# A change to a kernel

A Trainium2 kernel in Tile for eight cores. Each change is traced through the code before it is run; then its result is given, and at the end why.

## The inputs

From the reference program:

~~~python
kernel_name = 'mk_early_fusion_d1_tok_img768_r4_66c0dc'
~~~

The reference program's inputs, by name, type and shape, before any split over the cores:

~~~text
x: bfloat16 [16, 3, 128, 128]
txt: bfloat16 [16, 32, 192]
L0_tok_conv_w: bfloat16 [192, 3, 16, 16]
L0_tok_conv_b: bfloat16 [192]
L0_tok_wq: bfloat16 [192, 192]
L0_tok_bq: bfloat16 [192]
L0_tok_wk: bfloat16 [192, 192]
L0_tok_bk: bfloat16 [192]
L0_tok_wv: bfloat16 [192, 192]
L0_tok_bv: bfloat16 [192]
L0_tok_wo: bfloat16 [192, 192]
L0_tok_bo: bfloat16 [192]
L0_attn_W_in: bfloat16 [192, 768]
L0_attn_conv_w: bfloat16 [4, 1, 384]
L0_attn_conv_b: bfloat16 [384]
L0_attn_W_x: bfloat16 [384, 80]
L0_attn_W_dt: bfloat16 [48, 384]
L0_attn_b_dt: bfloat16 [384]
L0_attn_A_log: bfloat16 [384, 16]
L0_attn_D_param: bfloat16 [384]
L0_attn_W_out: bfloat16 [384, 192]
L0_ffn_w_in: bfloat16 [1024, 192]
L0_ffn_g_in: bfloat16 [192]
L0_ffn_w_out: bfloat16 [192, 512]
L0_ffn_g_out: bfloat16 [512]
~~~

## The kernel

This version passes the check below.

~~~python
import numpy as np
import ml_dtypes
from concourse import mybir
_C8 = ("core_a", "core_b", "hbm")
BF = mybir.dt.bfloat16
F16 = mybir.dt.float16
F32 = mybir.dt.float32
AF = mybir.ActivationFunctionType
ALU = mybir.AluOpType
AX = mybir.AxisListType
LN_EPS = 1e-5
RMS_EPS = 1e-6
Q_EPS = 1e-5
ROUND_M = 12582912.0
A_LOG_MAX = 78.0
NEG_LN_EPS = 27.631021115928547
def input_shard_spec():
    return {
        "x": (_C8, None, None, None),
        "txt": (_C8, None, None),
    }
def bc(ap, axis, n):
    a = ap.unsqueeze(axis)
    sh = list(a.shape)
    sh[axis] = n
    return a.broadcast_to(sh)
def _consts():
    p = np.arange(128)
    ident = (p[:, None] == p[None, :]).astype(np.float32)
    m32 = np.zeros((128, 32), np.float32)
    m32[:96] = ((p[:96, None] % 32) == p[None, :32])
    uinc = np.zeros((128, 96), np.float32)
    uinc[:96] = (p[:96, None] <= p[None, :96])
    return np.concatenate([ident, m32, uinc], axis=1).astype(ml_dtypes.bfloat16)
def kernel(tc, ins, outs):
    nc = tc.nc
    V, S, G, T, SY = nc.vector, nc.scalar, nc.gpsimd, nc.tensor, nc.sync
    out = outs[0]
    cst_d = nc.inline_tensor(_consts(), name="cst_tab")
    from contextlib import ExitStack
    with ExitStack() as es:
        W = es.enter_context(tc.sbuf_pool(name="w", bufs=1))
        R2 = es.enter_context(tc.sbuf_pool(name="r2", bufs=2))
        P = es.enter_context(tc.psum_pool(name="ps", bufs=1))
        def bank(shape, dt=F32):
            return P.tile(shape, dt, name="pS", tag="pS", bufs=3)
        def bank2(shape, dt=F32):
            return P.tile(shape, dt, name="pC", tag="pC", bufs=2)
        def ybank(shape, dt=F32):
            return P.tile(shape, dt, name="pY", tag="pY", bufs=1)
        def wt(name, shape, dt=BF):
            return W.tile(shape, dt, name=name)
        def warm(n, rhs, alloc=ybank):
            wp = alloc([128, 512])
            for _ in range(n):
                T.matmul(wp[:], rhs[:, 0:128], rhs[:, 0:512], start=True, stop=True)
        sched = ExitStack()
        sched.enter_context(tc.manual_schedule())
        Wdt = wt("Wdt", [96, 384])
        Vbd_f = wt("warmw", [128, 512])
        V.memset(Vbd_f[:], 0.0)
        V.memset(Wdt[:], 0.0)
        xin = wt("xin", [96, 1024])
        SY.dma_start(out=xin[:], in_=ins["x"].rearrange("b c (r y) w -> (b c r) (y w)", y=8))
        cst = wt("cst", [128, 256])
        SY.dma_start(out=cst[:], in_=cst_d[:, :])
        ident = cst[:, 0:128]
        m32 = cst[0:96, 128:160]
        uinc = cst[0:96, 160:256]
        cw = wt("cw", [96, 2, 768])
        SY.dma_start(out=cw[:], in_=ins["L0_tok_conv_w"].rearrange("(t p) c y x -> p t (c y x)", p=96))
        wnat = wt("wnat", [96, 4, 2, 192])
        for i, k in enumerate(("wq", "wk", "wv", "wo")):
            SY.dma_start(out=wnat[:, i], in_=ins["L0_tok_" + k].rearrange("(t p) i -> p t i", p=96))
        Win = wt("Win", [96, 2, 768])
        SY.dma_start(out=Win[:], in_=ins["L0_attn_W_in"].rearrange("(t p) o -> p t o", p=96))
        cwb = wt("cwb", [96, 4, 384])
        SY.dma_start(out=cwb[:], in_=ins["L0_attn_conv_w"].rearrange("k u d -> (u k) d").partition_broadcast(96))
        Wx = wt("Wx", [128, 3, 80])
        SY.dma_start(out=Wx[:], in_=ins["L0_attn_W_x"].rearrange("(t p) o -> p t o", p=128))
        SY.dma_start(out=Wdt[0:48, :], in_=ins["L0_attn_W_dt"][:, :])
        SY.dma_start(out=Wdt[48:49, :], in_=ins["L0_attn_b_dt"].rearrange("(o d) -> o d", o=1))
        Dv = wt("Dv", [128, 3])
        SY.dma_start(out=Dv[:], in_=ins["L0_attn_D_param"].rearrange("(t p) -> p t", p=128))
        fin = wt("fin", [128, 8, 192])
        SY.dma_start(out=fin[:], in_=ins["L0_ffn_w_in"].rearrange("(p t) i -> p t i", p=128))
        fout = wt("fout", [96, 2, 512])
        SY.dma_start(out=fout[:], in_=ins["L0_ffn_w_out"].rearrange("(t p) i -> p t i", p=96))
        Wout = wt("Wout", [128, 3, 192])
        SY.dma_start(out=Wout[:], in_=ins["L0_attn_W_out"].rearrange("(t p) o -> p t o", p=128))
        gin = wt("gin", [96, 192])
        SY.dma_start(out=gin[:], in_=ins["L0_ffn_g_in"][:].partition_broadcast(96))
        gout = wt("gout", [96, 512])
        SY.dma_start(out=gout[:], in_=ins["L0_ffn_g_out"][:].partition_broadcast(96))
        wqT = wt("wqT", [97, 2, 12, 32])
        wkT = wt("wkT", [97, 2, 12, 32])
        wvT = wt("wvT", [97, 2, 192])
        woT = wt("woT", [97, 2, 192])
        V.memset(wqT[:], 0.0)
        V.memset(wkT[:], 0.0)
        cb = wt("cb", [96, 2])
        G.dma_start(out=cb[:], in_=ins["L0_tok_conv_b"].rearrange("(t p) -> p t", p=96))
        alog = wt("alog", [96, 12, 16])
        G.dma_start(out=wqT[96:97, 0, :, 0:16], in_=ins["L0_tok_bq"].rearrange("(o h d) -> o h d", o=1, d=16))
        G.dma_start(out=wkT[96:97, 0, :, 0:16], in_=ins["L0_tok_bk"].rearrange("(o h d) -> o h d", o=1, d=16))
        G.dma_start(out=wvT[96:97, 0, :], in_=ins["L0_tok_bv"].rearrange("(o i) -> o i", o=1))
        G.dma_start(out=woT[96:97, 0, :], in_=ins["L0_tok_bo"].rearrange("(o i) -> o i", o=1))
        for g in range(3):
            G.dma_start(out=alog[32 * g:32 * g + 32], in_=ins["L0_attn_A_log"].rearrange("(k d) n -> d k n", d=32))
        alT = wt("alT", [128, 3, 16])
        G.dma_start(out=alT[:], in_=ins["L0_attn_A_log"].rearrange("(t p) n -> p t n", p=128))
        H = wt("H", [96, 2, 192], F32)
        txt = wt("txt", [96, 2, 192])
        G.dma_start(out=txt[64:96], in_=ins["txt"].rearrange("b l e -> l b e"))
        W4 = wt("W4", [97, 4, 2, 384])
        G.dma_start(out=W4[96:97, 3, 0, :], in_=ins["L0_attn_conv_b"].rearrange("(o d) -> o d", o=1))
        tT = wt("tT", [97, 2, 128])
        aoT = wt("aoT", [97, 2, 128])
        V.memset(tT[96:97, 0, :], 1.0)
        V.memset(aoT[96:97, 0, :], 1.0)
        Vbd = wt("Vbd", [128, 2, 2, 3, 128])
        V.memset(Vbd[:], 0.0)
        ones = wt("ones", [128, 128], F32)
        V.memset(ones[:], 1.0)
        mhalf = wt("mhalf", [128, 2], F32)
        V.memset(mhalf[:], -0.5)
        mone = wt("mone", [128, 1], F32)
        V.memset(mone[:], -1.0)
        half = wt("half", [128, 1], F32)
        V.memset(half[:], 0.5)
        sgb = wt("sgb", [128, 1], F32)
        V.memset(sgb[:], -NEG_LN_EPS)
        uexc = wt("uexc", [96, 96], F32)
        G.affine_select(out=uexc[:], in_=ones[0:96, 0:96], pattern=[[-1, 96]], compare_op=ALU.is_gt, fill=0.0, base=0, channel_multiplier=1)
        xnT = wt("xnT", [97, 2, 2, 99])
        G.memset(xnT[:, :, :, 0:3], 0.0)
        G.memset(xnT[96:97, 0, :, 3:99], 1.0)
        dtrT = wt("dtrT", [96, 192])
        G.memset(dtrT[:], 1.0)
        warm(6, Vbd_f)
        xt_ps = bank([128, 8, 96], BF)
        xp = wt("xp", [96, 8, 8, 16])
        xin4 = xin.rearrange("p (y w x) -> p w y x", y=8, w=8)
        V.tensor_copy(out=xp[:, 0:4], in_=xin4[:, 0:4])
        V.tensor_copy(out=xp[:, 4:8], in_=xin4[:, 4:8])
        for w in range(8):
            T.transpose(xt_ps[:, w, :], xp[:, w].rearrange("p y x -> p (y x)"), ident[0:96, 0:96])
        XT = wt("XT", [128, 8, 96])
        V.tensor_copy(out=XT[:, 0:4], in_=xt_ps[:, 0:4])
        S.copy(out=XT[:, 4:8], in_=xt_ps[:, 4:8])
        WcT = wt("WcT", [128, 6, 192])
        for hf in range(2):
            cps = bank2([128, 3, 2, 96], BF)
            cv = cps
            for kk in range(3):
                k = hf * 3 + kk
                for t in range(2):
                    T.transpose(cv[:, kk, t, :], cw[:, t, 128 * k:128 * k + 128], ident[0:96, 0:96])
            (S.copy if hf else V.tensor_copy)(out=WcT[:, 3 * hf:3 * hf + 3, :], in_=cps.rearrange("p k t e -> p k (t e)"))
        def watt(i, wT):
            wps = bank([96, 2, 192], BF)
            for ti in range(2):
                for to in range(2):
                    T.transpose(wps[:, ti, 96 * to:96 * to + 96], wnat[:, i, to, 96 * ti:96 * ti + 96], ident[0:96, 0:96])
            if i < 2:
                dst, src = wT[0:96, :, :, 0:16], wps.rearrange("p k (h d) -> p k h d", d=16)
            else:
                dst, src = wT[0:96], wps[:]
            (S.copy if i % 2 else V.tensor_copy)(out=dst, in_=src)
        watt(0, wqT)
        watt(1, wkT)
        XTv = XT.rearrange("p w (b c h f) -> p c f b h w", b=2, c=3, h=8)
        t_pss = [bank2([96, 128]), bank2([96, 128])]
        for t in range(2):
            for k in range(6):
                T.matmul(t_pss[t].rearrange("p (b h w) -> p b h w", b=2, h=8), WcT[:, k, 96 * t:96 * t + 96], XTv[:, k // 2, k % 2], start=k == 0, stop=k == 5)
        V.tensor_scalar(out=tT[0:96, 0], in0=t_pss[0][:], scalar1=cb[:, 0:1], scalar2=None, op0=ALU.add)
        S.activation(out=tT[0:96, 1], in_=t_pss[1][:], func=AF.Identity, bias=cb[:, 1:2])
        watt(2, wvT)
        watt(3, woT)
        qT = wt("qT", [128, 3, 128])
        kT = wt("kT", [128, 3, 128])
        for wT, dst, eng in ((wqT, qT, 0), (wkT, kT, 1)):
            qps = bank([128, 3, 128])
            wv_ = wT.rearrange("p k h d -> p k (h d)")
            for t in range(3):
                T.matmul(qps[:, t], wv_[0:97, 0, 128 * t:128 * t + 128], tT[0:97, 0], start=True, stop=False)
                T.matmul(qps[:, t], wv_[0:96, 1, 128 * t:128 * t + 128], tT[0:96, 1], start=False, stop=True)
            (V.tensor_copy if eng else S.copy)(out=dst[:], in_=qps[:])
        def w4(k):
            V.tensor_tensor(out=W4[0:96, k], in0=Win[:, :, 0:384], in1=bc(cwb[:, k], 1, 2), op=ALU.mult)
        w4(0)
        Abd = wt("Abd", [96, 12, 16, 32])
        def abd(q, eng=G):
            eng.tensor_tensor(out=Abd[:, q], in0=bc(Asp[:, 16 * q:16 * q + 16], 2, 32), in1=bc(m32, 1, 16), op=ALU.mult)
        Ae = wt("Ae", [96, 192], F32)
        Asp = wt("Asp", [96, 192])
        Ap = wt("Ap", [128, 3, 16], F32)
        G.tensor_scalar(out=Ae[:], in0=alog.rearrange("p k n -> p (k n)"), scalar1=A_LOG_MAX, scalar2=None, op0=ALU.min)
        vps = bank([128, 2, 192])
        for b in range(2):
            for u in range(2):
                o = vps[64 * u:64 * u + 64, b]
                T.matmul(o, tT[0:97, 0, 64 * b:64 * b + 64], wvT[0:97, 0], start=True, stop=False, tile_position=(0, 64 * u))
                T.matmul(o, tT[0:96, 1, 64 * b:64 * b + 64], wvT[0:96, 1], start=False, stop=True, tile_position=(0, 64 * u))
        sc = [bank2([128, 2, 512]), bank2([128, 2, 512])]
        for h4 in range(4):
            for t in range(3):
                for b in range(2):
                    T.matmul(sc[h4 // 2][64 * b:64 * b + 64, h4 % 2, 64 * t:64 * t + 64],
                             qT[32 * h4:32 * h4 + 16, t, 64 * b:64 * b + 64],
                             kT[32 * h4:32 * h4 + 16, t, 64 * b:64 * b + 64], start=True, stop=True,
                             tile_position=(32 * h4, 64 * b))
        for u in range(2):
            src = vps[64 * u:64 * u + 64].rearrange("p b (j z) -> p b j z", z=32)[:, :, :, 16 * u:16 * u + 16]
            dst = Vbd[64 * u:64 * u + 64].rearrange("p b t c z -> p b (t c) z")[:, :, :, 16 * u:16 * u + 16]
            S.copy(out=dst, in_=src)
        A = wt("A", [128, 12, 64])
        Av = A.rearrange("p (t h) m -> p h t m", h=4)
        rsf = wt("rsf", [128, 12], F32)
        rse = wt("rse", [128, 12, 16])
        rsv = rsf.rearrange("p (t h) -> p h t", h=4)
        AT = wt("AT", [128, 6, 128])
        S.activation(out=Ae[:], in_=Ae[:], func=AF.Exp)
        G.tensor_copy(out=Asp[:], in_=Ae[:])
        G.tensor_tensor(out=Asp[64:96], in0=Ae[64:96], in1=Asp[64:96], op=ALU.subtract)
        abd(0)
        abd(1)
        G.tensor_copy(out=H[64:96], in_=txt[64:96])
        G.tensor_scalar(out=Ap[:], in0=alT[:], scalar1=A_LOG_MAX, scalar2=None, op0=ALU.min)
        for q in range(2, 5):
            abd(q)
        for g in range(2):
            scv = sc[g][:, :, 0:192].rearrange("p i (t m) -> p i t m", m=64)
            mx = R2.tile([128, 2, 3], F32, name="mx")
            V.tensor_reduce(out=mx[:], in_=scv, axis=AX.X, op=ALU.max)
            sub = R2.tile([128, 2, 3, 64], F32, name="sub")
            V.tensor_tensor(out=sub[:], in0=scv, in1=bc(mx[:], 3, 64), op=ALU.subtract)
            S.activation(out=Av[:, 2 * g:2 * g + 2], in_=sub[:], func=AF.Exp, scale=0.25)
        warm(7, Vbd_f)
        for g in range(2):
            tp = bank([128, 3, 128], BF)
            for t in range(3):
                T.transpose(tp[:, t], A[:, 4 * t + 2 * g:4 * t + 2 * g + 2].rearrange("p h m -> p (h m)"), ident)
            ATv = AT.rearrange("p (t g) n -> p g t n", g=2)
            S.copy(out=ATv[:, g], in_=tp[:])
            warm(3, Vbd_f)
            V.tensor_reduce(out=rsv[:, 2 * g:2 * g + 2], in_=Av[:, 2 * g:2 * g + 2], axis=AX.X, op=ALU.add)
        V.reciprocal(out=rsf[:], in_=rsf[:])
        V.tensor_copy(out=rse[:], in_=bc(rsf[:], 2, 16))
        rps = bank([96, 2, 128])
        for t in range(2):
            T.matmul(rps[:, t], rse[:, 6 * t:6 * t + 6].rearrange("p h d -> p (h d)"), ident, start=True, stop=True)
        rsT = wt("rsT", [96, 2, 128], F32)
        S.copy(out=rsT[:], in_=rps[:])
        aps = ybank([96, 2, 128])
        for t in range(2):
            for b in range(2):
                vg = Vbd[:, b, t].rearrange("p c z -> p (c z)")
                for c in range(3):
                    T.matmul(aps[:, t, 64 * b:64 * b + 64], vg[:, 96 * c:96 * c + 96], AT[:, 3 * t + c, 64 * b:64 * b + 64], start=c == 0, stop=c == 2)
        V.tensor_tensor(out=aoT[0:96], in0=aps[:], in1=rsT[:], op=ALU.mult)
        S.activation(out=Ap[:], in_=Ap[:], func=AF.Exp)
        w4(1)
        w4(2)
        warm(2, Vbd_f)
        hps = [bank([64, 192]), bank([64, 192])]
        for b in range(2):
            T.matmul(hps[b][:], aoT[0:97, 0, 64 * b:64 * b + 64], woT[0:97, 0], start=True, stop=False)
            T.matmul(hps[b][:], aoT[0:96, 1, 64 * b:64 * b + 64], woT[0:96, 1], start=False, stop=True)
        V.tensor_copy(out=H[0:64, 0], in_=hps[0][:])
        S.copy(out=H[0:64, 1], in_=hps[1][:])
        S.preload_act_table(AF.Silu)
        mv = wt("mv", [96, 2, 2], F32)
        for b in range(2):
            st = R2.tile([96, 6], F32, name="st")
            V.bn_stats(out=st[:], in_=H[:, b])
            V.bn_aggr(out=mv[:, b], in_=st[:])
        ve = wt("ve", [96, 2], F32)
        V.tensor_scalar(out=ve[:], in0=mv[:, :, 1], scalar1=LN_EPS, scalar2=None, op0=ALU.add)
        rstd = wt("rstd", [96, 2], F32)
        G.tensor_tensor(out=rstd[:], in0=ve[:], in1=mhalf[0:96], op=ALU.pow)
        for q in range(5, 10):
            abd(q)
        asum = {}
        def absum(nm, src, np_):
            a_ = wt("as_" + nm, [np_, 1], F32)
            jk = R2.tile([np_, src.shape[1] * src.shape[2]], BF, name="u1", bufs=1)
            S.activation(out=jk[:], in_=src.rearrange("p a b -> p (a b)"), func=AF.Abs, accum_out=a_[:])
            asum[nm] = a_
        absum("in", fin, 128)
        w4(3)
        warm(10, Vbd_f)
        xn = wt("xn", [96, 2, 192])
        xps = bank([96, 2, 2, 96], BF)
        for b in range(2):
            V.tensor_scalar(out=xn[:, b], in0=H[:, b], scalar1=mv[:, b, 0:1], scalar2=rstd[:, b:b + 1], op0=ALU.subtract, op1=ALU.mult)
            for t in range(2):
                T.transpose(xps[:, t, b], xn[:, b, 96 * t:96 * t + 96], ident[0:96, 0:96])
        mp = ybank([128, 2])
        T.matmul(mp[:, 0:1], ones[:], asum["in"][:], start=True, stop=True)
        V.tensor_copy(out=xnT[0:96, 0, :, 3:99], in_=xps[:, 0])
        S.copy(out=xnT[0:96, 1, :, 3:99], in_=xps[:, 1])
        absum("out", fout, 96)
        uT = wt("uT", [128, 3, 192])
        for t in range(3):
            ups = bank([128, 192]) if t else bank2([128, 192])
            i = 0
            for k in range(4):
                for kt in range(2):
                    kp = 97 if (k == 3 and kt == 0) else 96
                    T.matmul(ups.rearrange("p (b l) -> p b l", b=2), W4[0:kp, k, kt, 128 * t:128 * t + 128], xnT[0:kp, kt, :, k:k + 96], start=i == 0, stop=i == 7)
                    i += 1
            S.activation(out=uT[:, t], in_=ups[:], func=AF.Silu)
        tern = {}
        tspec = {"in": (0, fin, 128, 1536, 1024 * 192), "out": (1, fout, 96, 1024, 512 * 192)}
        def ternary(nm):
            mi, src, np_, n, cnt = tspec[nm]
            sv = src.rearrange("p a b -> p (a b)")
            ws = wt("ws_" + nm, [128, 1], F32)
            V.tensor_scalar(out=ws[:], in0=mp[:, mi:mi + 1], scalar1=1.0 / cnt, scalar2=Q_EPS, op0=ALU.mult, op1=ALU.max)
            u1 = R2.tile([np_, n], BF, name="u1", bufs=1)
            u2 = R2.tile([np_, n], BF, name="u2", bufs=1)
            V.tensor_scalar(out=u1[:], in0=sv, scalar1=2.0, scalar2=ws[0:np_, :], op0=ALU.mult, op1=ALU.is_gt)
            V.tensor_scalar(out=u2[:], in0=sv, scalar1=-2.0, scalar2=ws[0:np_, :], op0=ALU.mult, op1=ALU.is_gt)
            tq = wt("tq_" + nm, [np_, n])
            V.tensor_tensor(out=tq[:], in0=u1[:], in1=u2[:], op=ALU.subtract)
            wq_ = wt("wq_" + nm, [128, 1], F32)
            V.tensor_scalar(out=wq_[:], in0=ws[:], scalar1=Q_EPS, scalar2=None, op0=ALU.mult)
            wsq[nm] = wq_
            tern[nm] = (tq, ws)
        ident16 = wt("ident16", [96, 96], F16)
        wsq = {}
        abd(10, V)
        abd(11, V)
        ternary("in")
        mp = ybank([128, 2])
        T.matmul(mp[:, 1:2], ones[0:96, :], asum["out"][:], start=True, stop=True)
        dps = bank([48, 192])
        for t in range(3):
            T.matmul(dps[:], Wx[:, t, 0:48], uT[:, t], start=t == 0, stop=t == 2)
        V.tensor_copy(out=dtrT[0:48], in_=dps[:])
        ctp = bank([16, 192])
        for t in range(3):
            T.matmul(ctp[:], Wx[:, t, 64:80], uT[:, t], start=t == 0, stop=t == 2)
        CT = wt("CT", [16, 192])
        V.tensor_scalar(out=CT[:], in0=ctp[:], scalar1=1e12, scalar2=None, op0=ALU.mult)
        bdC = wt("bdC", [16, 16, 192])
        def mk_bdc(b):
            G.affine_select(out=bdC[:, :, 96 * b:96 * b + 96], in_=bc(CT[:, 96 * b:96 * b + 96], 1, 16), pattern=[[1, 16], [0, 96]],
                            compare_op=ALU.is_equal, fill=0.0, base=0, channel_multiplier=-1)
        mk_bdc(0)
        ternary("out")
        delta = wt("delta", [96, 2, 384], F32)
        for b in range(2):
            zps = bank([96, 384])
            T.matmul(zps[:], dtrT[:, 96 * b:96 * b + 96], Wdt[:], start=True, stop=True)
            S.activation(out=delta[:, b], in_=zps[:], func=AF.Softplus)
        S.preload_act_table(AF.Sigmoid)
        rtp = [ybank([128, 192]), bank2([128, 2, 192])]
        rts = [rtp[0][:], rtp[1][:, 0], rtp[1][:, 1]]
        RTf = wt("RTf", [128, 3, 192], F32)
        for b in range(2):
            for t in range(3):
                T.matmul(rts[t][:, 96 * b:96 * b + 96], delta[:, b, 128 * t:128 * t + 128], uexc[:], start=True, stop=True)
        btp = bank([16, 192])
        for t in range(3):
            T.matmul(btp[:], Wx[:, t, 48:64], uT[:, t], start=t == 0, stop=t == 2)
        BT = wt("BT", [16, 192])
        gps = bank2([128, 4, 256])
        for t in range(3):
            for kt in range(2):
                T.matmul(gps[:, t, 0:192].rearrange("p (b l) -> p b l", b=2), Win[:, kt, 384 + 128 * t:512 + 128 * t], xnT[0:96, kt, :, 3:99], start=kt == 0, stop=kt == 1)
        V.tensor_copy(out=RTf[:, 0], in_=rts[0])
        Rh = wt("Rh", [128, 3, 192])
        Rl = wt("Rl", [128, 3, 192])
        R3 = wt("R3", [96, 4, 3, 192])
        Gt = wt("Gt", [128, 3, 16, 192])
        w = wt("w", [96, 2, 384])
        UBC = wt("UBC", [96, 2, 16, 96])
        sg = wt("sgr", [128, 3, 192])
        rT = wt("rT", [128, 3, 192])
        def s2(h):
            dt, n0 = h // 2, 8 * (h % 2)
            na, npl = (2, 1) if h == 0 else (0, 4)
            S2 = R2.tile([128, 8, 192], F32, name="S2")
            nd = 8 - na - npl
            a0, a1, a2 = n0 + na, n0 + na + npl, n0 + 8
            V.tensor_tensor(out=S2[:, na + npl:], in0=bc(RTf[:, dt], 1, nd), in1=bc(Ap[:, dt, a1:a2], 2, 192), op=ALU.mult)
            G.tensor_tensor(out=S2[:, na:na + npl], in0=bc(RTf[:, dt], 1, npl), in1=bc(Ap[:, dt, a0:a1], 2, 192), op=ALU.mult)
            for n in range(n0, n0 + na):
                S.activation(out=Gt[:, dt, n], in_=rts[0], func=AF.Sigmoid, scale=Ap[:, dt, n:n + 1], bias=sgb[:])
            if h == 0:
                S.copy(out=RTf[:, 1:3], in_=rtp[1][:])
            S.activation(out=Gt[:, dt, a0:a2], in_=S2[:, na:], func=AF.Sigmoid, bias=sgb[:])
        def wmul(b):
            utp = bank([96, 384], BF)
            for t in range(3):
                T.transpose(utp[:, 128 * t:128 * t + 128], uT[:, t, 96 * b:96 * b + 96], ident)
            V.tensor_tensor(out=w[:, b], in0=delta[:, b], in1=utp[:], op=ALU.mult)
        def ubc(b, q):
            op_ = bank2([96, 2, 512])
            for i in range(2):
                n0 = 8 * q + 4 * i
                T.matmul(op_[:, i, 0:384].rearrange("p (n l) -> p n l", l=96), BT[:, 96 * b:96 * b + 96], bdC[:, n0:n0 + 4, 96 * b:96 * b + 96], start=True, stop=True)
            V.tensor_tensor(out=UBC[:, b, 8 * q:8 * q + 8].rearrange("p (i n) l -> p i n l", i=2), in0=op_[:, :, 0:384].rearrange("p i (n l) -> p i n l", l=96),
                            in1=bc(bc(uinc, 1, 4), 1, 2), op=ALU.mult)
        s2(0)
        s2(1)
        V.tensor_copy(out=Rh[:], in_=RTf[:])
        V.tensor_tensor(out=Rl[:], in0=RTf[:], in1=Rh[:], op=ALU.subtract)
        for j in range(4):
            for g, src in ((0, Rh), (2, Rh), (1, Rl)):
                SY.dma_start(out=R3[32 * g:32 * g + 32, j], in_=src[32 * j:32 * j + 32])
        s2(2)
        V.tensor_copy(out=BT[:], in_=btp[:])
        wmul(0)
        s2(3)
        wmul(1)
        S.activation(out=sg[:], in_=gps[:, 0:3, 0:192], func=AF.Sigmoid)
        s2(4)
        mk_bdc(1)
        s2(5)
        G.tensor_copy(out=ident16[:], in_=ident[0:96, 0:96])
        ubc(0, 0)
        V.tensor_tensor(out=rT[:], in0=gps[:, 0:3, 0:192], in1=sg[:], op=ALU.mult)
        diagD = wt("diagD", [128, 3, 128])
        for t in range(3):
            V.tensor_scalar(out=diagD[:, t], in0=ident, scalar1=Dv[:, t:t + 1], scalar2=None, op0=ALU.mult)
        h1 = wt("h1", [96, 2, 192], F32)
        yg = wt("yg", [128, 2, 3, 96])
        units = [(b, dg) for b in range(2) for dg in range(3)]
        Vts, Xts, Pts, cps_, yps = {}, {}, {}, {}, {}
        def s_mm(i, kk):
            b, dg = units[i]
            if kk == 0:
                Pts[i] = R2.tile([96, 16, 128], BF, name="Pt")
            sp = bank([96, 16, 32])
            T.matmul(sp.rearrange("p n d -> p (n d)"), R3[:, kk, dg, 96 * b:96 * b + 96], Abd[:, 4 * dg + kk].rearrange("p n d -> p (n d)"), start=True, stop=True)
            S.activation(out=Pts[i][:, :, 32 * kk:32 * kk + 32], in_=sp[:], func=AF.Exp, scale=-1.0)
        def v_mul(i):
            b, dg = units[i]
            nv = 13
            Vt = R2.tile([96, nv, 128], BF, name="Vt")
            Vp = R2.tile([96, 16 - nv, 128], BF, name="Vp")
            Vts[i] = lambda n: Vt[:, n] if n < nv else Vp[:, n - nv]
            for eng, n0, n1, d in ((V, 0, nv, Vt), (G, nv, 16, Vp)):
                eng.tensor_tensor(out=d[:], in0=Pts[i][:, n0:n1], in1=bc(w[:, b, 128 * dg:128 * dg + 128], 1, n1 - n0), op=ALU.mult)
        def cum(i, q, evac=False):
            b, dg = units[i]
            cp = bank2([128, 2, 512])
            cps_[i, q] = cp
            for n in range(8):
                T.matmul(cp[:, n // 4, 96 * (n % 4):96 * (n % 4) + 96], Vts[i](8 * q + n), UBC[:, b, 8 * q + n], start=True, stop=True)
            if q and not evac:
                return
            cb_ = R2.tile([128, 2, 384], BF, name="cb_")
            S.copy(out=cb_[:], in_=cp[:, :, 0:384])
            cps_[i, q + 2] = cb_
        def x_mul(i, part=None):
            b, dg = units[i]
            if i not in Xts:
                Xts[i] = R2.tile([128, 16, 96], BF, name="Xt")
            Xt = Xts[i]
            for q in part or ((0, 1) if (i, 3) in cps_ else (1, 0)):
                src = cps_[i, q + 2][:] if (i, q + 2) in cps_ else cps_[i, q][:, :, 0:384]
                V.tensor_tensor(out=Xt[:, 8 * q:8 * q + 8].rearrange("p (i n) l -> p i n l", i=2), in0=src.rearrange("p i (n l) -> p i n l", l=96),
                                in1=Gt[:, dg, 8 * q:8 * q + 8, 96 * b:96 * b + 96].rearrange("p (i n) l -> p i n l", i=2), op=ALU.mult)
        def y_acc(i):
            b, dg = units[i]
            yp = bank([128, 96]) if i == 5 else ybank([128, 96])
            yps[i] = yp
            T.matmul(yp[:], diagD[:, dg], uT[:, dg, 96 * b:96 * b + 96], start=True, stop=False)
            order = (*range(16),) if (i, 3) in cps_ else (*range(8, 16), *range(8))
            for n in order:
                T.matmul(yp[:], ident, Xts[i][:, n], start=False, stop=n == order[-1])
        def gate(i):
            b, dg = units[i]
            V.tensor_tensor(out=yg[:, b, dg], in0=yps[i][:], in1=rT[:, dg, 96 * b:96 * b + 96], op=ALU.mult)
        def resid(b):
            ops = bank([96, 192])
            for dg in range(3):
                T.matmul(ops[:], yg[:, b, dg], Wout[:, dg], start=dg == 0, stop=dg == 2)
            return lambda: V.tensor_tensor(out=h1[:, b], in0=ops[:], in1=H[:, b], op=ALU.add)
        for kk in range(3):
            s_mm(0, kk)
        ubc(0, 1)
        warm(3, Gt[:, 1, 8:16].rearrange("p n l -> p (n l)"))
        ubc(1, 0)
        warm(3, Gt[:, 2, 0:8].rearrange("p n l -> p (n l)"))
        def small(nm):
            return R2.tile([96, 1], F32, name=nm)
        def fin_t(kt):
            tq = tern["in"][0].rearrange("p (t i) -> p t i", t=8)
            fp = bank([96, 8, 128], BF)
            for t in range(8):
                T.transpose(fp[:, t], tq[:, t, 96 * kt:96 * kt + 96], ident)
            S.copy(out=finT[:, kt], in_=fp[:])
        def fout_t():
            tq = tern["out"][0].rearrange("p (t i) -> p t i", t=2)
            fp = bank([128, 4, 2, 96], BF)
            for k in range(4):
                for t in range(2):
                    T.transpose(fp[:, k, t], tq[:, t, 128 * k:128 * k + 128], ident[0:96, 0:96])
            S.copy(out=foutT[:], in_=fp.rearrange("p k t o -> p k (t o)"))
        class Ffn:
            def __init__(f, b):
                f.b = b
            def bn(f):
                f.st = R2.tile([96, 6], F32, name="st2")
                V.bn_stats(out=f.st[:], in_=h1[:, f.b])
            def aggr(f):
                f.m2 = R2.tile([96, 2], F32, name="m2")
                V.bn_aggr(out=f.m2[:], in_=f.st[:])
            def inv(f, ek, ws, tag):
                k = small("kw" + tag)
                G.tensor_tensor(out=k[:], in0=ek, in1=mone[0:96], op=ALU.pow)
                G.tensor_tensor(out=k[:], in0=k[:], in1=ws[0:96], op=ALU.mult)
                return k
            def v(f):
                f.kv = small("kv")
                V.tensor_scalar(out=f.kv[:], in0=f.m2[:, 1:2], scalar1=(1.0 + RMS_EPS) * Q_EPS ** 2, scalar2=RMS_EPS * LN_EPS * Q_EPS ** 2, op0=ALU.mult, op1=ALU.add)
                G.tensor_tensor(out=f.kv[:], in0=f.kv[:], in1=half[0:96], op=ALU.pow)
                f.kw = f.inv(f.kv[:], wsq["in"], "a")
            def y1(f):
                f.y = R2.tile([96, 192], F32, name="y1")
                V.scalar_tensor_tensor(out=f.y[:], in0=h1[:, f.b], scalar=f.m2[:, 0:1], in1=gin[:], op0=ALU.subtract, op1=ALU.mult)
            def red(f, eng=V):
                f.my = small("my")
                V.tensor_reduce(out=f.my[:], in_=f.y[:], axis=AX.X, op=ALU.max, apply_absolute_value=True)
            def acq(f, n=192, tag="a"):
                ac, rc = small("ac" + tag), small("rc" + tag)
                V.tensor_scalar(out=ac[:], in0=f.my[:], scalar1=f.kv[:], scalar2=1.0 / 127.0, op0=ALU.max, op1=ALU.mult)
                V.reciprocal(out=rc[:], in_=ac[:])
                f.q = R2.tile([96, n], F16, name="q" + tag)
                V.tensor_scalar(out=f.q[:], in0=f.y[:], scalar1=rc[:], scalar2=1536.0, op0=ALU.mult, op1=ALU.add)
                f.scl = small("scl" + tag)
                G.tensor_tensor(out=f.scl[:], in0=ac[:], in1=f.kw[:], op=ALU.mult)
            def tr(f):
                f.qp = bank([96, 2, 96], F16)
                for t in range(2):
                    T.transpose(f.qp[:, t], f.q[:, 96 * t:96 * t + 96], ident16[0:96, 0:96])
            def evac(f):
                f.qT = R2.tile([96, 2, 96], BF, name="qT1")
                V.tensor_scalar(out=f.qT[:], in0=f.qp[:], scalar1=1536.0, scalar2=127.0, op0=ALU.subtract, op1=ALU.min)
            def mm(f):
                f.gps = bank2([96, 512])
                f.ups = bank([96, 512])
                for o, ps in ((1, f.gps), (0, f.ups)):
                    for kt in range(2):
                        T.matmul(ps.rearrange("p (q t) -> p t q", t=8), f.qT[:, kt], finT[:, kt, :, 64 * o:64 * o + 64], start=kt == 0, stop=kt == 1)
            def silu(f):
                f.sgl = R2.tile([96, 512], F32, name="sgl", tag="Pt")
                S.activation(out=f.sgl[:], in_=f.gps[:], func=AF.Silu, scale=f.scl[:])
            def y2(f):
                f.yy = R2.tile([96, 512], F32, name="y2", tag="Vt")
                V.scalar_tensor_tensor(out=f.yy[:], in0=f.ups[:], scalar=f.scl[:], in1=f.sgl[:], op0=ALU.mult, op1=ALU.mult)
                sq = R2.tile([96, 512], BF, name="sq")
                f.ss = small("ss")
                S.activation(out=sq[:], in_=f.yy[:], func=AF.Square, accum_out=f.ss[:])
            def y3(f, eng=V):
                f.y = R2.tile([96, 512], F32, name="y3", tag="S2")
                eng.tensor_tensor(out=f.y[:], in0=f.yy[:], in1=gout[:], op=ALU.mult)
            def k2(f):
                f.kv = small("k2")
                V.tensor_scalar(out=f.kv[:], in0=f.ss[:], scalar1=Q_EPS ** 2 / 512, scalar2=RMS_EPS * Q_EPS ** 2, op0=ALU.mult, op1=ALU.add)
                G.tensor_tensor(out=f.kv[:], in0=f.kv[:], in1=half[0:96], op=ALU.pow)
                f.kw = f.inv(f.kv[:], wsq["out"], "b")
            def tr2(f):
                f.qp = bank([128, 4, 96], F16)
                for t in range(4):
                    T.transpose(f.qp[:, t], f.q[:, 128 * t:128 * t + 128], ident16[0:96, 0:96])
            def evac2(f):
                f.qT = R2.tile([128, 4, 96], BF, name="qT2")
                V.tensor_scalar(out=f.qT[:], in0=f.qp[:], scalar1=1536.0, scalar2=127.0, op0=ALU.subtract, op1=ALU.min)
            def mm2(f):
                f.o2 = bank([96, 192])
                for t in range(4):
                    T.matmul(f.o2[:], f.qT[:, t], foutT[:, t], start=t == 0, stop=t == 3)
            def mine(f):
                V.scalar_tensor_tensor(out=mine[:, f.b], in0=f.o2[:], scalar=f.scl[:], in1=h1[:, f.b], op0=ALU.mult, op1=ALU.add)
            def send(f):
                recvs.remote_dma_broadcast_einops(every[:, f.b], mine[:, f.b], remote_sem=recvs.sems[f.b], repeat="R p f -> S p R f")
                recvs.wait_inc(recvs.sems[f.b], 16, acquire=[every[:, f.b]])
        mine = wt("mine", [96, 2, 192])
        every = wt("every", [96, 2, 8, 192])
        recvs = es.enter_context(tc.collective(replica_groups=[list(range(8))], shared_outs=[every[:, 0], every[:, 1]], sems=2))
        f0, f1 = Ffn(0), Ffn(1)
        finT = wt("finT", [96, 2, 8, 128])
        foutT = wt("foutT", [128, 4, 192])
        for i in range(-1, 4):
            if 0 <= i - 1:
                cum(i - 1, 0)
            if 0 < i + 1:
                s_mm(i + 1, 0)
            if 0 <= i - 1:
                cum(i - 1, 1)
            if 0 < i + 1:
                s_mm(i + 1, 1)
                if i == 0:
                    warm(2, Vbd_f)
                s_mm(i + 1, 2)
                if i == 0:
                    warm(2, Vbd_f)
            if 0 <= i - 2:
                y_acc(i - 2)
            s_mm(i + 1, 3)
            if 0 <= i:
                v_mul(i)
            if i == 0:
                ubc(1, 1)
            if 0 <= i - 1:
                x_mul(i - 1)
            if 0 <= i - 2:
                gate(i - 2)
        cum(3, 0)
        s_mm(5, 0)
        cum(3, 1)
        s_mm(5, 1)
        s_mm(5, 2)
        y_acc(2)
        v_mul(4)
        x_mul(3, (1,))
        gate(2)
        s_mm(5, 3)
        h1_0 = resid(0)
        x_mul(3, (0,))
        h1_0()
        cum(4, 0)
        cum(4, 1, True)
        y_acc(3)
        v_mul(5)
        x_mul(4)
        gate(3)
        f0.bn()
        f0.aggr()
        f0.v()
        cum(5, 0)
        cum(5, 1, True)
        y_acc(4)
        fin_t(0)
        x_mul(5)
        gate(4)
        f0.y1()
        y_acc(5)
        gate(5)
        h1_1 = resid(1)
        fin_t(1)
        S.preload_act_table(AF.Silu)
        fout_t()
        f0.red()
        h1_1()
        f0.acq()
        f0.tr()
        f1.bn()
        f0.evac()
        f0.mm()
        warm(4, Vbd_f)
        f0.silu()
        f1.aggr()
        f1.v()
        f1.y1()
        f1.red()
        f1.acq()
        f1.tr()
        f0.y2()
        f1.evac()
        f0.y3(G)
        f1.mm()
        warm(3, Vbd_f)
        f1.silu()
        f0.red()
        f0.k2()
        f0.acq(512, "b")
        f0.tr2()
        f1.y2()
        f0.evac2()
        f0.mm2()
        f1.y3()
        f1.k2()
        f1.red()
        warm(3, Vbd_f)
        f1.acq(512, "b")
        f1.tr2()
        f0.mine()
        f0.send()
        f1.evac2()
        f1.mm2()
        f1.mine()
        f1.send()
        sched.close()
        for b in range(2):
            for h in range(4):
                (S if h % 2 else SY).dma_start(out=out[4 * h + b:4 * h + b + 3:2].rearrange("r l e -> l r e"), in_=every[:, b, 2 * h:2 * h + 2])
~~~

## The check

Each version is built for the chip and then run in the instruction-level simulator with its race detector on. The run must end, and the outputs must be finite and agree with the reference within bounds. A version can fail by a data race, a semaphore race, a deadlock, NaN or inf, wrong values, a read of memory that it has not written, or a refusal by the build. The simulator fills memory that was never written with NaN and refuses most reads of bytes that still belong to an earlier tile. Tile gives a tile its slot at its first write; tiles of one tag take their slots in the order in which the code first writes them, while other ready work may be reordered; a deadlock over slots is found when the kernel is built.

## Change 1, to the kernel above

~~~diff
--- before.py
+++ after.py
@@ -124,6 +124,8 @@
         V.memset(ones[:], 1.0)
         mhalf = wt("mhalf", [128, 2], F32)
         V.memset(mhalf[:], -0.5)
+        m1536 = wt("m1536", [128, 1], F32)
+        V.memset(m1536[:], 1536.0)
         mone = wt("mone", [128, 1], F32)
         V.memset(mone[:], -1.0)
         half = wt("half", [128, 1], F32)
@@ -482,20 +484,28 @@
             for dg in range(3):
                 T.matmul(ops[:], yg[:, b, dg], Wout[:, dg], start=dg == 0, stop=dg == 2)
             return lambda: V.tensor_tensor(out=h1[:, b], in0=ops[:], in1=H[:, b], op=ALU.add)
-        for kk in range(3):
-            s_mm(0, kk)
+        finT = wt("finT", [96, 2, 8, 128])
+        foutT = wt("foutT", [128, 4, 192])
+        def ubc1(p):
+            op_ = ybank([96, 4, 96])
+            T.matmul(op_[:], BT[:, 96:192], bdC[:, 4 * p:4 * p + 4, 96:192], start=True, stop=True)
+            V.tensor_tensor(out=UBC[:, 1, 4 * p:4 * p + 4], in0=op_[:], in1=bc(uinc, 1, 4), op=ALU.mult)
+        def fin_t(kt, alloc):
+            tq = tern["in"][0].rearrange("p (t i) -> p t i", t=8)
+            fp = alloc([96, 8, 128], BF)
+            for t in range(8):
+                T.transpose(fp[:, t], tq[:, t, 96 * kt:96 * kt + 96], ident)
+            V.tensor_copy(out=finT[:, kt], in_=fp[:])
+        s_mm(0, 0)
+        s_mm(0, 1)
         ubc(0, 1)
-        warm(3, Gt[:, 1, 8:16].rearrange("p n l -> p (n l)"))
-        ubc(1, 0)
-        warm(3, Gt[:, 2, 0:8].rearrange("p n l -> p (n l)"))
+        s_mm(0, 2)
+        warm(3, Vbd_f)
+        fin_t(0, bank2)
+        fin_t(1, ybank)
+        warm(2, Vbd_f, bank2)
         def small(nm):
             return R2.tile([96, 1], F32, name=nm)
-        def fin_t(kt):
-            tq = tern["in"][0].rearrange("p (t i) -> p t i", t=8)
-            fp = bank([96, 8, 128], BF)
-            for t in range(8):
-                T.transpose(fp[:, t], tq[:, t, 96 * kt:96 * kt + 96], ident)
-            S.copy(out=finT[:, kt], in_=fp[:])
         def fout_t():
             tq = tern["out"][0].rearrange("p (t i) -> p t i", t=2)
             fp = bank([128, 4, 2, 96], BF)
@@ -528,14 +538,19 @@
             def red(f, eng=V):
                 f.my = small("my")
                 V.tensor_reduce(out=f.my[:], in_=f.y[:], axis=AX.X, op=ALU.max, apply_absolute_value=True)
-            def acq(f, n=192, tag="a"):
+            def acr(f, tag="a"):
                 ac, rc = small("ac" + tag), small("rc" + tag)
                 V.tensor_scalar(out=ac[:], in0=f.my[:], scalar1=f.kv[:], scalar2=1.0 / 127.0, op0=ALU.max, op1=ALU.mult)
                 V.reciprocal(out=rc[:], in_=ac[:])
-                f.q = R2.tile([96, n], F16, name="q" + tag)
-                V.tensor_scalar(out=f.q[:], in0=f.y[:], scalar1=rc[:], scalar2=1536.0, op0=ALU.mult, op1=ALU.add)
+                f.rc = rc
                 f.scl = small("scl" + tag)
                 G.tensor_tensor(out=f.scl[:], in0=ac[:], in1=f.kw[:], op=ALU.mult)
+            def quant(f, n=192, tag="a", act=False):
+                f.q = R2.tile([96, n], F16, name="q" + tag)
+                if act:
+                    S.activation(out=f.q[:], in_=f.y[:], func=AF.Identity, scale=f.rc[:], bias=m1536[0:96])
+                else:
+                    V.tensor_scalar(out=f.q[:], in0=f.y[:], scalar1=f.rc[:], scalar2=1536.0, op0=ALU.mult, op1=ALU.add)
             def tr(f):
                 f.qp = bank([96, 2, 96], F16)
                 for t in range(2):
@@ -586,8 +601,6 @@
         every = wt("every", [96, 2, 8, 192])
         recvs = es.enter_context(tc.collective(replica_groups=[list(range(8))], shared_outs=[every[:, 0], every[:, 1]], sems=2))
         f0, f1 = Ffn(0), Ffn(1)
-        finT = wt("finT", [96, 2, 8, 128])
-        foutT = wt("foutT", [128, 4, 192])
         for i in range(-1, 4):
             if 0 <= i - 1:
                 cum(i - 1, 0)
@@ -601,18 +614,22 @@
                     warm(2, Vbd_f)
                 s_mm(i + 1, 2)
                 if i == 0:
-                    warm(2, Vbd_f)
+                    warm(1, Vbd_f)
             if 0 <= i - 2:
                 y_acc(i - 2)
             s_mm(i + 1, 3)
+            if i == -1:
+                ubc1(0)
             if 0 <= i:
                 v_mul(i)
             if i == 0:
-                ubc(1, 1)
+                ubc1(1)
             if 0 <= i - 1:
                 x_mul(i - 1)
             if 0 <= i - 2:
                 gate(i - 2)
+            if i in (1, 2):
+                ubc1(i + 1)
         cum(3, 0)
         s_mm(5, 0)
         cum(3, 1)
@@ -637,50 +654,53 @@
         f0.v()
         cum(5, 0)
         cum(5, 1, True)
+        S.preload_act_table(AF.Silu)
         y_acc(4)
-        fin_t(0)
         x_mul(5)
+        f0.y1()
+        f0.red()
         gate(4)
-        f0.y1()
         y_acc(5)
         gate(5)
+        fout_t()
         h1_1 = resid(1)
-        fin_t(1)
-        S.preload_act_table(AF.Silu)
-        fout_t()
-        f0.red()
+        f0.acr()
+        f0.quant(act=True)
         h1_1()
-        f0.acq()
+        f1.bn()
         f0.tr()
-        f1.bn()
+        warm(2, Vbd_f)
         f0.evac()
         f0.mm()
+        f0.silu()
         warm(4, Vbd_f)
-        f0.silu()
         f1.aggr()
         f1.v()
         f1.y1()
         f1.red()
-        f1.acq()
+        f1.acr()
+        f1.quant()
         f1.tr()
         f0.y2()
+        f0.y3(G)
         f1.evac()
-        f0.y3(G)
         f1.mm()
-        warm(3, Vbd_f)
+        warm(4, Vbd_f)
         f1.silu()
+        f0.k2()
         f0.red()
-        f0.k2()
-        f0.acq(512, "b")
+        f1.y2()
+        f0.acr("b")
+        f0.quant(512, "b", True)
         f0.tr2()
-        f1.y2()
+        f1.y3()
+        f1.k2()
         f0.evac2()
         f0.mm2()
-        f1.y3()
-        f1.k2()
+        warm(3, Vbd_f)
         f1.red()
-        warm(3, Vbd_f)
-        f1.acq(512, "b")
+        f1.acr("b")
+        f1.quant(512, "b")
         f1.tr2()
         f0.mine()
         f0.send()
~~~

### Trace

1. The diff, hunk by hunk.
 - Constants: new `m1536`, [128,1] F32, memset to 1536.0 on the Vector engine.
 - Pre-loop block: `finT`/`foutT` handles move up. New `ubc1(p)` uses a `pY` tile [96,4,96] F32. `fin_t(kt, alloc)` evacuates on Vector. `s_mm(0,2)` moves after `ubc(0,1)`, `ubc(1,0)` goes, the warms change, and `fin_t(0, bank2)` and `fin_t(1, ybank)` run here.
 - `acq` splits into `acr` (statistics, `f.rc`, `f.scl`) and `quant` (optionally on ScalarE).
 - The old `finT`/`foutT` lines go.
 - Loop: one warm is shortened; `ubc1(0)` at i=-1, `ubc1(1)` at i=0, `ubc1(2)` and `ubc1(3)` at i=1,2.
 - Tail: table preload, `y1`, `red`, `fout_t`, `bn`, `silu`, `y3`, `k2`, `y2` and the warms are reordered.

2. PSUM size. `pS` is 3 one-bank slots. `pC` is 2 slots of [128,2,512] F32, 4 KiB, so 4 banks. `pY` is 1 bank. The sum is 8, which is all of PSUM. The new `ybank([96,4,96])` is 4*96*4 = 1536 bytes, in one bank. `ybank([96,8,128], BF)` is 8*128*2 = 2048 bytes, exactly one bank. `bank2` holds the same 2048 bytes and the [128,512] F32 warm in its first bank. No slot grows.

3. Does `ubc1` fill all of `UBC[:,1]` before use? The write is `UBC[:, 1, 4 * p:4 * p + 4]`: p=0 gives n 0..3, p=1 gives 4..7, p=2 gives 8..11, p=3 gives 12..15. The readers are `cum(i,q)` with b=1, so units 3, 4 and 5. In the loop the largest call is `cum(i - 1, ...)` at i=3, which is unit 2, b=0. `cum(3, 0)` follows the loop, and p=3 is written at i=2. Every n is covered in time.

4. Operands of `ubc1`. Weights `BT[:, 96:192]` are [16,96]; moving `bdC[:, 4p:4p+4, 96:192]` is [16,4,96]; the output is [96,4,96], 384 columns. These match the old `ubc` with b=1, where n0 = 8q+4i. `bc(uinc, 1, 4)` is [96,4,96]. The b=1 half of `bdC` comes from `mk_bdc(1)`, before `ubc(0, 0)`; `BT` is copied after `s2(2)`. Only one tensor input of the Vector multiply is in PSUM, as the Trainium skill's PSUM page requires.

5. Could the single `pY` slot close a cycle? In code order: warm(3), `fin_t(1)` (read by its copy at once), `ubc1(0)`, two warms at i=0, `ubc1(1)`, `ubc1(2)` at i=1, then i=2: `y_acc(0)`, `gate(0)`, `ubc1(3)`. At i=3 come `y_acc(1)` and `gate(1)`. At i=1 `y_acc(-1)` does not run. In i=2 the `ubc1(3)` line stands after `gate(i - 2)`, so `yps[0]` has had its last reader. In the tail `y_acc(4)` is read by `gate(4)`; `y_acc(5)` takes `bank`; the next warm comes after. Each tile's last reader is written before the next tile's first write. The earlier `btp`, whose reader is `V.tensor_copy(out=BT[:]...`, also precedes warm(3).

6. `pC` slots: `rtp[1]`, `gps`, `ubc(0,0)`, `ubc(0,1)`, `fin_t(0)`, warm, `cum(0,0)`. `gps` is last read by `rT`, before `ubc(0,1)`. `ubc(0,0)` was read on the spot, before `fin_t(0)`. Later, `cum(i,1)` is read by `x_mul(i)` in the same iteration, ahead of the next `cum`. In the tail `f0.mm` and `f1.mm` take the slots of `cum(5,0)` and `cum(5,1)`, both copied to `cb_` by the `evac` rule. No cycle.

7. `pS` in the tail, three slots. `resid(0)` is read by `h1_0()`. Then `y_acc(5)`, `fout_t`, `resid(1)`, `f0.tr`, `f0.ups`, `f1.tr`, `f1.ups`, `f0.tr2`, `f0.o2`, `f1.tr2`, `f1.o2`. It is enough for each that the tile three places before has had its last reader:
 - `f0.tr` needs `gate(5)`, done.
 - `f0.ups` needs the copy in `fout_t`, done.
 - `f1.tr` needs `h1_1()`, written earlier.
 - `f1.ups` needs `f0.evac`, done.
 - `f0.tr2` needs `f0.y2`, done.
 - `f0.o2` needs `f1.evac`, done.
 - `f1.tr2` needs `f1.y2`, now before `f0.acr("b")`, done.
 - `f1.o2` needs `f0.evac2`, done.
 No wait points forward.

8. Does any Python name or field get read before it is set, or overwritten too soon? The first `f0.acr()` reads `f.my` from `f0.red()` (after `f0.y1()`), `f.kv` and `f.kw` from `f0.v()`; all precede. `f0.acr("b")` passes the tag as the first argument, which is `tag`. It replaces `f.scl` after `silu` and `y2` have used it. `f0.k2()` precedes it and follows `f0.y2()`, which makes `f.ss`. `f0.red()` follows `f0.y3(G)`, so it reads the `y3` tile. For f1, `y2`, `y3`, `k2`, `red`, `acr("b")`, `quant` come in that order. `finT` is bound before `fin_t` runs, and `foutT` before `fout_t`.

9. SBUF tags with two slots. `my` has four tiles: f0, f1, f0, f1; the third is written after `f0.acr()`, the fourth after `f1.acr()`. `rca`, `rcb`, `qa`, `qb`, `kv`, `kwa`, `kwb`, `k2`, `sclb` each have two. `sgl` under `Pt` takes slots of units 4 and 5, last read by `v_mul`. `y2` under `Vt` follows `cum(5,1)`. `y3` under `S2` follows the `s2` activations. The only new tile is `m1536`, 4 bytes plus padding; growth is small.

10. Is quantization on ScalarE legal and right? `S.activation(out=f.q[:], in_=f.y[:], func=AF.Identity, scale=f.rc[:], bias=m1536[0:96])` has F32 SBUF input, F16 SBUF output, and [96,1] F32 scale and bias. The Trainium skill's ScalarE page gives `func(scale * in + bias)` with per-partition pointers for both. The fused form rounds once in fp32 where Vector may round twice. Near 1536 fp16 spacing is 1, so only near ties can move by one code in 127. Whether the ScalarE write rounds to nearest, the skill does not say; a truncating conversion would bias f0 by half a code, a small relative error in a quantized branch.

11. Does the earlier Silu preload strand another function? After `S.preload_act_table(AF.Silu)` ScalarE runs Identity, Silu, copies and Square. The last Exp is in `s_mm(5, 3)`, written earlier. The ScalarE page lists cheap functions as filler in every set, and the back end inserts needed loads.

12. `fin_t` operands: `tq_in` is written by `ternary("in")` well before; the transposes start on 256-byte steps, in pairs of full words. `V.tensor_copy` from PSUM BF16 to SBUF is a legal read. `warm(2, Vbd_f, bank2)` reads the zeroed `warmw`. `s_mm(0,0)` still makes `Pts[0]`, and `s_mm(0,3)` at i=-1 completes it before `v_mul(0)`.

13. No semaphore or collective line changes: `send` order stays f0 then f1, after each `mine`. The riskiest new access is `ubc1(3)` in the single `pY` slot shared with `y_acc`; it is closed by `gate(i - 2)` standing before it. The remaining doubt is ScalarE rounding and unseen bounds. The forecast is a pass.

Verdict before the run: it passes the check (chance of passing: 90 in 100).

### Result

The version passed the check.

## Why change 1 passed

A near version deadlocked:

~~~text
concourse.bass_interp.DeadlockException: Deadlock detected!
Tile pY_815 (needed by I-816, InstMatmult from kernel.py::491) is waiting for a slot of tag 'pY' (without tag= or offset=, a tile's tag is its name) of pool 'ps' (bufs=1); all of that tag's slots are held by pY_787.
If the tiles on a line above must be live at the same time, raise bufs= for their tag or give some of them another tag.
Core 0, ins I-817, InstTensorTensor from kernel.py::492 deadlocked waiting for instruction I-816, InstMatmult from kernel.py::491 to complete in instruction I-817
[cut]
~~~

From that version to this one:

~~~diff
--- before.py
+++ after.py
@@ -627,8 +627,8 @@
             if 0 <= i - 1:
                 x_mul(i - 1)
-                if i < 3:
-                    ubc1(i + 1)
             if 0 <= i - 2:
                 gate(i - 2)
+            if i in (1, 2):
+                ubc1(i + 1)
         cum(3, 0)
         s_mm(5, 0)
~~~

It holds because `ubc1` borrows the single `pY` slot only when that slot is free. `ybank` asks for `bufs=1`, and `y_acc(i)` for units 0 to 4 uses the same tag. At i=2 `y_acc(0)` fills the slot, and its only reader is the multiply in `gate(0)`. In this version `ubc1(3)` stands after `gate(i - 2)`, under `if i in (1, 2):`, so that reader comes first on the Vector engine.

The near version called `ubc1(i + 1)` inside `if 0 <= i - 1:`, before the gate. The same two calls ran, at i=1 and i=2. At i=1 no `gate` runs and the slot is free. At i=2 the new tile needed the slot of `yps[0]`, while its own Vector multiply stood ahead of `gate(0)` in the order fixed by `tc.manual_schedule()`. The message fits: I-816, a matmul, waits for `pY`, held by pY_787, and I-817, a TensorTensor, waits for I-816. That pY_787 is the `y_acc(0)` tile is likely; the message does not name its writer.

The deciding rule is one slot per `bufs=1` tag, held by a tile that is read at least until its last reader. The message states the one slot and that another tile holds it; that the slot of a tile that is read comes free only after that tile's last reader follows from how Tile releases a tile. The order of the two Vector multiplies comes from the code.

The trace in hindsight. The forecast was right. Step 5 decided it: it walked the `pY` tiles in code order and closed i=2 with `ubc1(3)` standing after `gate(i - 2)`. The near version shows that this order is what matters. Step 7's walk over the three `pS` slots also recounts correctly.

One sentence of step 5 is false in its place: it counts `btp` with the `pY` tiles, but `btp = bank([16, 192])` takes a `pS` slot. The `pY` tile before `warm(3, Vbd_f)` is `rtp[0]`, read by the copy into `RTf[:, 0]` and by the two Sigmoid activations of `s2(0)`, all written earlier, so the conclusion of the step stands. 

Steps 10 and 13 left ScalarE rounding to F16 and the bounds open; the pass settles that the simulator's values stay within them, and the rounding on a chip was not run.

To carry over. When a helper is moved onto a `bufs=1` PSUM tag under a manual schedule, find the tile holding that slot at each call and check that its last access, on whatever engine, is written before the helper's first write of the new tile.
